# A change to a kernel

A Trainium2 kernel in raw Bass. Each change is traced through the code before it is run; then its result is given, and at the end why.

## The kernel

This version passes the check below. Parts that the changes do not touch are left out, as marked.

~~~python
from contextlib import ExitStack
import concourse.bass as bass
from concourse import mybir
ALU = mybir.AluOpType
ACT = mybir.ActivationFunctionType
AXX = mybir.AxisListType.X
F32 = mybir.dt.float32
# ... lines 8 to 13 stand in the diff
DT = 64
HID = 1024
KT = D // P
HH = H // KT
NP = H // 2
DE = DH + 1
NT = 2
TC = NT * P
NCH = NB * S // TC
CB = TC // S
NI = NT * KT
NJ = HID // P
# ... lines 26 to 29 left out
CHAIN = 3 + 3 * NEWTON
ROOT_SEED = 0x5F3759DF
WCOL = {w: 512 * n for n, w in enumerate(["k0", "q0", "v0", "o0", "k1", "q1", "v1", "o1"])}
WCOL["gate"], WCOL["hid"], WCOL["out"] = 4096, 4096 + 2 * HID, 4096 + 4 * HID
WBLK = 512
NWB = (4096 + 6 * HID) // WBLK
# ... lines 36 to 45 stand in the diff
        eng.wait_ge(s, count)
def build(nc, a, out):
    ctx = ExitStack()
    with ctx:
        def sb(name, shape, dt=F32):
            return ctx.enter_context(nc.sbuf_tensor(name, shape, dt))
        def sem(name):
            return ctx.enter_context(nc.semaphore(name))
        ps = ctx.enter_context(nc.psum_tensor("ps", [P, 8, 512], F32))
        mod_dram = nc.dram_tensor("mod_rows_dram", [NB, 2 * D], F32, kind="Internal").ap()
        w_stage = sb("w_stage", [P, NSTAGE, WBLK])
        w_hi = sb("w_hi", [P, NWB * WBLK], F32R)
        w_lo = sb("w_lo", [P, NWB * WBLK], F32R)
        ident = sb("ident", [P, P])
        seq_sel = sb("seq_sel", [S, P], F32R)
        mask_u8 = sb("mask_u8", [S, S], U8)
# ... lines 62 to 84 stand in the diff
        probs_T = sb("probs_T", [P, 2, 4 * P])
        inv_sum = sb("inv_sum", [P, H])
        o_row = sb("o_row", [P, NT, D])
# ... lines 88 to 98 stand in the diff
        root = sb("root", [P, 3, NT])
        root_i = sb("root_i", [P, NT], I32)
        root_a = sb("root_a", [P, NT])
        root_b = sb("root_b", [P, NT])
# ... lines 103 to 115 stand in the diff
        ident_ready, v_ones_set = sem("ident_ready"), sem("v_ones_set")
        sel_ready, mask_ready = sem("sel_ready"), sem("mask_ready")
# ... lines 118 to 124 stand in the diff
        scores_ready, max_ready, max_clamped = sem("scores_ready"), sem("max_ready"), sem("max_clamped")
        shifted_ready, probs_ready = sem("shifted_ready"), sem("probs_ready")
        pT_ready, pT_copied = sem("pT_ready"), sem("pT_copied")
        pv_ready, inv_ready, o_ready = sem("pv_ready"), sem("inv_ready"), sem("o_ready")
        oT_ready, o_hi_ready, o_lo_ready = sem("oT_ready"), sem("o_hi_ready"), sem("o_lo_ready")
# ... lines 130 to 136 stand in the diff
        xs_gb_ready = [sem(f"xs_gb_ready{n}") for n in range(2)]
        ff_hi_ready, ff_lo_ready = sem("ff_hi_ready"), sem("ff_lo_ready")
        gu_ready, tanh_ready, gate_ready = sem("gu_ready"), sem("tanh_ready"), sem("gate_ready")
        h_ready, h_hi_ready, h_lo_ready = sem("h_ready"), sem("h_hi_ready"), sem("h_lo_ready")
        acc_ready, res_ready = sem("acc_ready"), sem("res_ready")
        block = ctx.enter_context(nc.Block())
        CONSTS = (
# ... lines 144 to 151 stand in the diff
            return t.rearrange("p k (b s) -> p k b s", s=S)
        def mod_of(which, c):
            return modT[:, which, :, bass.ds(c * CB, CB)].unsqueeze(3).to_broadcast([P, KT, CB, S])
        def w_parts(name, k, c0, n, width=D):
            at = WCOL[name] + k * width + c0
            return w_hi[:, at:at + n], w_lo[:, at:at + n]
        @block.sync
        def _(sp):
            def load_w(n):
                wait(sp, w_hi_done, n - NSTAGE + 1)
# ... lines 162 to 178 stand in the diff
                for b in range(CB):
                    sp.dma_start(mod_tile[S * (b % 2):S * (b % 2) + S, b // 2, :],
                                 mod_dram[bass.ds(c * CB + b, 1)].rearrange("a n -> (a n)")
                                 .partition_broadcast(S)).then_inc(modtile_landed, 16)
# ... lines 183 to 295 stand in the diff
                wait(act, pT_ready, n - 1)
                act.activation(probs[:, i % 2, :], shifted[:, i % 2, :], ACT.Exp, scale=SCALE)\
                    .then_inc(probs_ready, 1)
# ... lines 299 to 303 left out
            def output_hi(c, l):
                act.wait_ge(oT_ready, 2 * c + l + 1)
                wait(act, y_ready, 2 * c + l)
                act.activation(o_hi[:], ps[:, OTB, :], ACT.Copy).then_inc(o_hi_ready, 1)
            def squares(src, n, waits, done):
                for s, count in waits:
                    wait(act, s, count)
                for t in range(NT):
                    ins = act.activation(sq_junk[:, t, :], src(t), ACT.Square,
                                         accum_out=sumsq[:, n, t:t + 1])
                ins.then_inc(done, 1)
# ... lines 315 to 319 left out
            def hidden_hi(f, j):
                act.wait_ge(h_ready, NJ * f + j + 1)
                act.activation(h_hi[:, j % 2, :], h_T[:, j % 2, :], ACT.Copy).then_inc(h_hi_ready, 1)
            def hidden(f, j):
# ... lines 324 to 371 stand in the diff
            dve.tensor_scalar(mask_neg[:], mask_u8[:].unsqueeze(1).to_broadcast([S, HH, S]), -BIG,
                              None, ALU.mult).then_inc(mask_ready, 1)
            dve.wait_ge(ident_ready, 1)
            dve.tensor_copy(seq_sel[:].rearrange("q (a r) -> q a r", a=2),
                            ident[0:S, 0:S].unsqueeze(1).to_broadcast([S, 2, S])).then_inc(sel_ready, 1)
# ... lines 377 to 379 left out
            dve.tensor_tensor(mod_rows[:, 0:D], ps[0:NB, 0, D:2 * D], bc_rows[:, D:2 * D], ALU.add)\
                .then_inc(mod_chain, 1)
            dve.wait_ge(mod_chain, 2)
            dve.scalar_tensor_tensor(out=mod_rows[:, 0:D], in0=mod_rows[:, 0:D], scalar=1.0,
                                     in1=rms_rows[:], op0=ALU.add, op1=ALU.mult).then_inc(mod_chain, 1)
            dve.wait_ge(mod_ready, 2)
            dve.tensor_tensor(modT[:].rearrange("p w k b -> p (w k) b"),
# ... lines 387 to 414 stand in the diff
                dve.wait_ge(max_ready, n + 1)
                if l == 0:
                    dve.tensor_scalar(row_max[:], row_max[:], -BIG / 2, None, ALU.max)\
                        .then_inc(max_clamped, 1)
                    dve.wait_ge(max_clamped, NI * c + i + 1)
# ... lines 420 to 423 left out
            def norm_output(c, l, t):
# ... lines 425 to 434 left out
            def output_lo(c, l):
                dve.wait_ge(o_hi_ready, 2 * c + l + 1)
                dve.tensor_tensor(o_lo[:].rearrange("p t k s -> p (t k s)"), ps[:, OTB, :],
                                  o_hi[:].rearrange("p t k s -> p (t k s)"), ALU.subtract)\
                    .then_inc(o_lo_ready, 1)
# ... lines 440 to 458 left out
            def modulate_y(c):
                inverse_root(c, 0, y_squared, c + 1)
                dve.wait_ge(modtile_landed, 16 * CB * (c + 1))
                wait(dve, x1_ready, c)
                for t in range(NT):
                    ins = dve.scalar_tensor_tensor(out=y_mod[:, t, :], in0=ps[:, YB, D * t:D * t + D],
                                                   scalar=root[:, 0, t:t + 1], in1=mod_tile[:, t, 0:D],
                                                   op0=ALU.mult, op1=ALU.mult)
# ... lines 467 to 473 stand in the diff
            def norm_x(n, c):
                inverse_root(c, 1 + n, x_squared, 2 * c + n + 1)
                wait(dve, xsT_ready[n], c)
                for t in range(NT):
                    ins = dve.tensor_scalar(xs_row[n][:, t, :], (x1, x2)[n][:, t, :],
                                            root[:, 1 + n, t:t + 1], None, ALU.mult)
                ins.then_inc(xs_ready[n], 1)
            def gain_in(n, c):
                dve.wait_ge(xsT_ready[n], c + 1)
                wait(dve, xs_gb_ready[n], c)
                dve.tensor_tensor(by_seq(xs_g[n][:]),
                                  ps[:, XTB[n], :].rearrange("p (k b s) -> p k b s", k=KT, s=S),
                                  mod_of(2 * n, c), ALU.mult).then_inc(xs_g_ready[n], 1)
            def ff_input_lo(f):
                dve.wait_ge(ff_hi_ready, f + 1)
                dve.tensor_tensor(ff_lo[:], xs_gb[1][:], ff_hi[:], ALU.subtract).then_inc(ff_lo_ready, 1)
            def hidden(f, j):
                if f is None:
                    return
                n = NJ * f + j
# ... lines 494 to 566 stand in the diff
                terms = [(x[i], y[j]) for x, y in pairs for i, j in ((0, 0), (0, 1), (1, 0))]
                for n, (x, y) in enumerate(terms):
                    mm = pe.matmul(dst, x, y, start=first and n == 0, stop=last and n == len(terms) - 1,
# ... lines 570 to 591 stand in the diff
                t, m = divmod(i, KT)
# ... lines 593 to 607 stand in the diff
                n = NI * (2 * c + l) + i
                pe.wait_ge(probs_ready, n + 1)
                wait(pe, pT_copied, n)
                for j in range(4):
                    mm = pe.transpose(ps[:, PT, P * j:P * j + P], probs[:, i % 2, P * j:P * j + P], ident[:])
                mm.then_inc(pT_ready, 1)
# ... lines 614 to 628 stand in the diff
                for t in range(NT):
                    for k in range(KT):
                        at = P * (KT * t + k)
                        mm = pe.transpose(ps[:, OTB, at:at + P], o_row[:, t, P * k:P * k + P], ident[:])
                mm.then_inc(oT_ready, 1)
            def output_product(c, l):
# ... lines 635 to 637 left out
                for t in range(NT):
                    mm = split_product(ps[:, YB, D * t:D * t + D],
# ... lines 640 to 643 left out
            def transpose_normed(n, c):
                pe.wait_ge(xs_ready[n], c + 1)
                for k in range(KT):
                    for t in range(NT):
                        at = TC * k + P * t
                        mm = pe.transpose(ps[:, XTB[n], at:at + P], xs_row[n][:, t, P * k:P * k + P], ident[:])
                mm.then_inc(xsT_ready[n], 1)
            def hidden(f, j):
# ... lines 652 to 657 left out
                for n, name in enumerate(("gate", "hid")):
                    mm = split_product(ps[:, GU[j % 2], TC * n:TC * n + TC],
# ... lines 660 to 664 left out
            def hidden_out(f, j):
# ... lines 666 to 670 left out
                for t in range(NT):
                    rows = slice(P * t, P * t + P)
                    mm = split_product(ps[:, ACC, D * t:D * t + D],
                                       [((h_hi[:, j % 2, rows], h_lo[:, j % 2, rows]),
                                         w_parts("out", j, 0, D))],
# ... lines 676 to 725 stand in the diff
    from concourse.bass_utils import run_bass_kernel_spmd
# ... lines 727 to 735 left out
    arrays = {
# ... lines 737 to 741 left out
        "bc": np.asarray(inputs["L0_cond_bc"]),
        "rms": np.asarray(inputs["L0_cond_rms_scale"]),
# ... lines 744 to 750 stand in the diff
    aps = {n: nc.dram_tensor(f"in_{n}", v.shape, mybir.dt.from_np(v.dtype), kind="ExternalInput").ap()
# ... lines 752 to 756 left out
~~~

## The check

Each version is built for the chip and then run in the instruction-level simulator with its race detector on. The run must end, and the outputs must be finite and agree with the reference within bounds. A version can fail by a data race, a semaphore race, a deadlock, NaN or inf, wrong values, a read of memory that it has not written, or a refusal by the build. The simulator fills memory that was never written with NaN and refuses most reads of bytes that still belong to an earlier tile.

## Change 1, to the kernel above

~~~diff
--- before.py
+++ after.py
@@ -8,6 +8,7 @@
 F32R = mybir.dt.float32r
 I32 = mybir.dt.int32
 U8 = mybir.dt.uint8
+BF16 = mybir.dt.bfloat16
 P = 128
 NB, S, D = 32, 64, 256
 H, DH = 16, 16
@@ -36,10 +37,11 @@
 NSTAGE = 3
 GU = (0, 1)
 ACC = 2
-SC, PT = 3, 4
-OB = (5, 6)
-QB, KB, VB = 6, 7, 5
-OTB, YB = 7, 5
+SC = (3, 4)
+PT = 5
+OB = (6, 7)
+KB, QB, VB = 7, 6, 5
+OTB, YB = 5, 7
 XTB = (6, 0)
 def wait(eng, s, count):
     if not (isinstance(count, int) and count <= 0):
@@ -62,23 +64,18 @@
         mask_neg = sb("mask_neg", [S, HH, S], F32R)
         condT = sb("condT", [DT, NB])
         condT_silu = sb("condT_silu", [DT, NB])
-        wcT = sb("wcT", [DT, 2 * D])
-        bc_rows = sb("bc_rows", [NB, 2 * D])
-        rms_rows = sb("rms_rows", [NB, D])
-        mod_rows = sb("mod_rows", [NB, 2 * D])
-        modw = sb("modw", [DT, 4, D])
         modb = sb("modb", [P, 4 * KT])
         modT = sb("modT", [P, 4, KT, NB])
         x_T = sb("x_T", [P, KT, TC])
         x_row = sb("x_row", [P, NT, D])
-        in_hi = sb("in_hi", [P, KT, TC], F32R)
-        in_lo = sb("in_lo", [P, KT, TC], F32R)
+        in_hi = [sb(f"in_hi{l}", [P, KT, TC], F32R) for l in range(2)]
+        in_lo = [sb(f"in_lo{l}", [P, KT, TC], F32R) for l in range(2)]
         ff_hi = sb("ff_hi", [P, KT, TC], F32R)
         ff_lo = sb("ff_lo", [P, KT, TC], F32R)
-        q_T = sb("q_T", [P, KT, TC])
-        k_T = sb("k_T", [P, KT, TC])
-        k_diag = sb("k_diag", [P, KT, HH, TC])
-        v_pairs = sb("v_pairs", [P, NT, 2, NP, 2 * DE])
+        q_T = [sb(f"q_T{l}", [P, KT, TC]) for l in range(2)]
+        k_T = [sb(f"k_T{l}", [P, KT, TC]) for l in range(2)]
+        k_diag = [sb(f"k_diag{l}", [P, KT, HH, TC]) for l in range(2)]
+        v_pairs = [sb(f"v_pairs{l}", [P, NT, 2, NP, 2 * DE]) for l in range(2)]
         row_max = sb("row_max", [P, HH])
         shifted = sb("shifted", [P, 2, HH * S])
         probs = sb("probs", [P, 2, HH * S])
@@ -88,11 +85,10 @@
         o_hi = sb("o_hi", [P, NT, KT, P], F32R)
         o_lo = sb("o_lo", [P, NT, KT, P], F32R)
         mod_tile = sb("mod_tile", [P, NT, 2 * D])
-        x_shift = sb("x_shift", [P, NT, D])
         y_mod = sb("y_mod", [P, NT, D])
         x1 = sb("x1", [P, NT, D])
         x2 = sb("x2", [P, NT, D])
-        sq_junk = sb("sq_junk", [P, NT, D])
+        sq_junk = sb("sq_junk", [P, NT, D], BF16)
         sumsq = sb("sumsq", [P, 3, NT])
         mean_sq = sb("mean_sq", [P, NT])
         root_bits = sb("root_bits", [P, NT], I32)
@@ -103,13 +99,19 @@
         xs_row = [sb(f"xs_row{n}", [P, NT, D]) for n in range(2)]
         xs_g = [sb(f"xs_g{n}", [P, KT, TC]) for n in range(2)]
         xs_gb = [sb(f"xs_gb{n}", [P, KT, TC]) for n in range(2)]
-        gate_t = sb("gate_t", [P, 2, TC])
-        gate_s = sb("gate_s", [P, TC])
-        h_T = sb("h_T", [P, 2, TC])
+        gate_t = w_stage[:, 0, :].rearrange("p (j s) -> p j s", j=2)
+        h_T = w_stage[:, 1, :].rearrange("p (j s) -> p j s", j=2)
+        gate_s = w_stage[:, 2, 0:TC]
         h_hi = sb("h_hi", [P, 2, TC], F32R)
         h_lo = sb("h_lo", [P, 2, TC], F32R)
+        sum_next = sb("sum_next", [P, NT, D])
         res_sum = sb("res_sum", [P, NT, D])
         res = sb("res", [P, NT, D])
+        wcT = x2[0:DT].rearrange("p t f -> p (t f)")
+        bc_rows = sum_next[0:NB].rearrange("p t f -> p (t f)")
+        mod_rows = res_sum[0:NB].rearrange("p t f -> p (t f)")
+        rms_rows = res[0:NB, 0, :]
+        modw = [t[0:DT, k, :] for t in (xs_g[1], xs_gb[1]) for k in range(KT)]
         w_landed = [sem(f"w_landed{n}") for n in range(NSTAGE)]
         w_hi_done, w_lo_done = sem("w_hi_done"), sem("w_lo_done")
         consts_landed, pool_set = sem("consts_landed"), sem("pool_set")
@@ -118,7 +120,8 @@
         silu_ready, mod_ready = sem("silu_ready"), sem("mod_ready")
         mod_chain, modT_done, mod_stored = sem("mod_chain"), sem("modT_done"), sem("mod_stored")
         xT_landed, xrow_landed, modtile_landed = sem("xT_landed"), sem("xrow_landed"), sem("modtile_landed")
-        kdiag_landed, res_stored = sem("kdiag_landed"), sem("res_stored")
+        kdiag_landed = [sem(f"kdiag_landed{l}") for l in range(2)]
+        res_stored = sem("res_stored")
         in_hi_ready, in_lo_ready = sem("in_hi_ready"), sem("in_lo_ready")
         k_ready, q_ready, v_ready = sem("k_ready"), sem("q_ready"), sem("v_ready")
         k_copied, q_copied, v_copied = sem("k_copied"), sem("q_copied"), sem("v_copied")
@@ -130,7 +133,8 @@
         y_ready = sem("y_ready")
         y_squared, x_squared, newton = sem("y_squared"), sem("x_squared"), sem("newton")
         shift_ready, y_mod_ready = sem("shift_ready"), sem("y_mod_ready")
-        x1_ready, x2_ready, res_sum_ready = sem("x1_ready"), sem("x2_ready"), sem("res_sum_ready")
+        x1_ready, x2_ready = sem("x1_ready"), sem("x2_ready")
+        sum_ready, sum_moved = sem("sum_ready"), sem("sum_moved")
         xs_ready = [sem(f"xs_ready{n}") for n in range(2)]
         xsT_ready = [sem(f"xsT_ready{n}") for n in range(2)]
         xs_g_ready = [sem(f"xs_g_ready{n}") for n in range(2)]
@@ -144,8 +148,8 @@
             (condT[:], a["condT"]), (wcT[:], a["wcT"]), (mask_u8[:], a["mask"]),
             (bc_rows[:], a["bc"].partition_broadcast(NB)),
             (rms_rows[:], a["rms"].partition_broadcast(NB)),
-            (modw[:, 0, :], a["g1wT"]), (modw[:, 1, :], a["b1wT"]),
-            (modw[:, 2, :], a["g2wT"]), (modw[:, 3, :], a["b2wT"]),
+            (modw[0], a["g1wT"]), (modw[1], a["b1wT"]),
+            (modw[2], a["g2wT"]), (modw[3], a["b2wT"]),
             (modb[:], a["modb"]),
         )
         def by_seq(t):
@@ -162,17 +166,12 @@
                 wait(sp, w_lo_done, n - NSTAGE + 1)
                 sp.dma_start(w_stage[:, n % NSTAGE, :], a["weights"][:, n * WBLK:(n + 1) * WBLK])\
                     .then_inc(w_landed[n % NSTAGE], 16)
-            for n in range(NSTAGE):
-                load_w(n)
-            for dst, src in CONSTS:
-                sp.dma_start(dst, src).then_inc(consts_landed, 16)
-            for n in range(NSTAGE, NWB):
-                load_w(n)
-            def loads(c):
+            def tokens(c):
                 wait(sp, in_lo_ready, 2 * c - 1)
                 sp.dma_start(x_T[:], a["xT"][bass.ds(c, 1)].rearrange("a p k s -> (a p) k s"))\
                     .then_inc(xT_landed, 16)
-                wait(sp, shift_ready, c)
+            def rows(c):
+                wait(sp, x1_ready, c)
                 sp.dma_start(x_row[:], a["x"][bass.ds(c, 1)].rearrange("a t p f -> (a p) t f"))\
                     .then_inc(xrow_landed, 16)
                 wait(sp, y_mod_ready, c)
@@ -183,113 +182,138 @@
             def keys(c, l):
                 sp.wait_ge(k_copied, 2 * c + l + 1)
                 for h in range(HH):
-                    rows = slice(DH * h, DH * h + DH)
-                    sp.dma_start(k_diag[rows, :, h, :], k_T[rows, :, :]).then_inc(kdiag_landed, 16)
-            def store(f):
-                sp.wait_ge(res_ready, f + 1)
-                sp.dma_start(out[bass.ds(f, 1)].rearrange("a t p f -> (a p) t f"), res[:])\
-                    .then_inc(res_stored, 16)
-            def turn(c):
-                loads(c)
-                keys(c, 0)
-                keys(c, 1)
+                    own = slice(DH * h, DH * h + DH)
+                    sp.dma_start(k_diag[l][own, :, h, :], k_T[l][own, :, :]).then_inc(kdiag_landed[l], 16)
+            def turn(c0, c1):
+                if c0 is not None:
+                    tokens(c0)
+                if c1 is not None:
+                    keys(c1, 1)
+                if c0 is not None:
+                    keys(c0, 0)
+                    rows(c0)
+            tokens(0)
+            for n in range(NSTAGE):
+                load_w(n)
+            for dst, src in CONSTS:
+                sp.dma_start(dst, src).then_inc(consts_landed, 16)
+            for n in range(NSTAGE, 8):
+                load_w(n)
+            keys(0, 0)
+            for n in range(8, 12):
+                load_w(n)
             sp.wait_ge(mod_stored, 16)
-            turn(0)
-            with sp.Fori(1, NCH) as c:
-                turn(c)
-                store(c - 1)
-            store(NCH - 1)
-            sp.wait_ge(res_stored, 16 * NCH)
+            rows(0)
+            for n in range(12, NWB):
+                load_w(n)
+            turn(1, 0)
+            turn(2, 1)
+            with sp.Fori(3, NCH) as c:
+                turn(c, c - 1)
+            turn(None, NCH - 1)
         @block.gpsimd
         def _(pool):
             pool.memset(ident[:], 0.0).then_inc(pool_set, 1)
-            pool.memset(k_diag[:], 0.0).then_inc(pool_set, 1)
-            pool.memset(v_pairs[:], 0.0).then_inc(pool_set, 1)
-            pool.wait_ge(pool_set, 3)
+            for l in range(2):
+                pool.memset(k_diag[l][:], 0.0).then_inc(pool_set, 1)
+                pool.memset(v_pairs[l][:], 0.0).then_inc(pool_set, 1)
+            pool.wait_ge(pool_set, 5)
             pool.affine_select(out=ident[:], in_=ident[:], compare_op=ALU.not_equal, fill=1.0,
                                base=0, pattern=[[-1, P]], channel_multiplier=1).then_inc(ident_ready, 1)
             pool.wait_ge(ident_ready, 1)
-            pool.memset(v_pairs[0:S, :, :, :, DH:DE], 1.0).then_inc(v_ones_set, 1)
-            pool.wait_ge(v_ones_set, 1)
-            pool.memset(v_pairs[S:P, :, :, :, DE + DH:2 * DE], 1.0).then_inc(v_ones_set, 1)
-            pool.wait_ge(v_ones_set, 2)
+            for l in range(2):
+                pool.memset(v_pairs[l][0:S, :, :, :, DH:DE], 1.0).then_inc(v_ones_set, 1)
+                pool.wait_ge(v_ones_set, 2 * l + 1)
+                pool.memset(v_pairs[l][S:P, :, :, :, DE + DH:2 * DE], 1.0).then_inc(v_ones_set, 1)
+                pool.wait_ge(v_ones_set, 2 * l + 2)
             pool.wait_ge(mod_chain, 3)
             pool.dma_start(mod_dram, mod_rows[:]).then_inc(mod_stored, 16)
             def shift_in(c):
                 pool.wait_ge(xrow_landed, 16 * (c + 1))
                 pool.wait_ge(modtile_landed, 16 * CB * (c + 1))
-                wait(pool, x1_ready, c)
-                pool.tensor_tensor(x_shift[:], x_row[:], mod_tile[:, :, D:2 * D], ALU.add)\
+                pool.tensor_tensor(x_row[:], x_row[:], mod_tile[:, :, D:2 * D], ALU.add)\
                     .then_inc(shift_ready, 1)
             def new_x1(c):
                 pool.wait_ge(y_mod_ready, c + 1)
                 pool.wait_ge(shift_ready, c + 1)
-                wait(pool, res_sum_ready, c)
+                wait(pool, sum_ready, c)
                 wait(pool, xs_ready[0], c)
-                pool.tensor_tensor(x1[:], y_mod[:], x_shift[:], ALU.add).then_inc(x1_ready, 1)
+                pool.tensor_tensor(x1[:], y_mod[:], x_row[:], ALU.add).then_inc(x1_ready, 1)
             def bias_in(n, c):
                 pool.wait_ge(xs_g_ready[n], c + 1)
-                wait(pool, in_hi_ready if n == 0 else ff_hi_ready, 2 * c if n == 0 else c)
+                wait(pool, (in_lo_ready, ff_lo_ready)[n], (2 * c, c)[n])
                 pool.tensor_tensor(by_seq(xs_gb[n][:]), by_seq(xs_g[n][:]), mod_of(2 * n + 1, c),
                                    ALU.add).then_inc(xs_gb_ready[n], 1)
             def sum_residuals(c):
                 pool.wait_ge(x2_ready, c + 1)
-                wait(pool, res_ready, c)
-                pool.tensor_tensor(res_sum[:], x1[:], x2[:], ALU.add).then_inc(res_sum_ready, 1)
+                wait(pool, sum_moved, c)
+                pool.tensor_tensor(sum_next[:], x1[:], x2[:], ALU.add).then_inc(sum_ready, 1)
+            def store(f):
+                pool.wait_ge(res_ready, f + 1)
+                pool.dma_start(out[bass.ds(f, 1)].rearrange("a t p f -> (a p) t f"), res[:])\
+                    .then_inc(res_stored, 16)
             def hidden_lo(f, j):
                 pool.wait_ge(h_hi_ready, NJ * f + j + 1)
                 pool.tensor_tensor(h_lo[:, j % 2, :], h_T[:, j % 2, :], h_hi[:, j % 2, :],
                                    ALU.subtract).then_inc(h_lo_ready, 1)
-            def turn(c, f):
+            def hidden(f, *js):
+                for j in js:
+                    if f is not None:
+                        hidden_lo(f, j)
+            def turn(c0, c1, f):
                 if f is not None:
                     bias_in(1, f)
-                if c is not None:
-                    shift_in(c)
-                for j in range(4):
-                    if f is not None:
-                        hidden_lo(f, j)
-                if c is not None:
-                    new_x1(c)
-                for j in range(4, 7):
-                    if f is not None:
-                        hidden_lo(f, j)
-                if c is not None:
-                    bias_in(0, c)
+                if c0 is not None:
+                    shift_in(c0)
+                hidden(f, 0)
+                if c1 is not None:
+                    sum_residuals(c1)
+                hidden(f, 1, 2)
+                if c0 is not None:
+                    hidden(f, 3)
+                    new_x1(c0)
+                    hidden(f, 4, 5)
+                    bias_in(0, c0)
+                    hidden(f, 6, 7)
+                else:
+                    hidden(f, 3, 4, 5, 6, 7)
                 if f is not None:
-                    hidden_lo(f, 7)
-                if c is not None:
-                    sum_residuals(c)
+                    store(f)
             pool.wait_ge(modT_done, 1)
-            turn(0, None)
-            with pool.Fori(1, NCH) as c:
-                turn(c, c - 1)
-            turn(None, NCH - 1)
+            turn(0, None, None)
+            turn(1, 0, None)
+            turn(2, 1, 0)
+            with pool.Fori(3, NCH) as c:
+                turn(c, c - 1, c - 2)
+            turn(None, NCH - 1, NCH - 2)
+            turn(None, None, NCH - 1)
+            pool.wait_ge(res_stored, 16 * NCH)
         @block.scalar
         def _(act):
             act.wait_ge(consts_landed, 16 * len(CONSTS))
             act.activation(condT_silu[:], condT[:], ACT.Silu).then_inc(silu_ready, 1)
-            for n in range(NWB):
-                act.wait_ge(w_landed[n % NSTAGE], 16 * (n // NSTAGE + 1))
-                act.activation(w_hi[:, n * WBLK:(n + 1) * WBLK], w_stage[:, n % NSTAGE, :], ACT.Copy)\
-                    .then_inc(w_hi_done, 1)
+            def weights_hi(*ns):
+                for n in ns:
+                    act.wait_ge(w_landed[n % NSTAGE], 16 * (n // NSTAGE + 1))
+                    act.activation(w_hi[:, n * WBLK:(n + 1) * WBLK], w_stage[:, n % NSTAGE, :], ACT.Copy)\
+                        .then_inc(w_hi_done, 1)
             def input_hi(c, l):
                 if l == 0:
                     act.wait_ge(xT_landed, 16 * (c + 1))
-                    wait(act, v_ready, 2 * c)
-                    wait(act, in_lo_ready, 2 * c)
+                    wait(act, v_ready, 2 * c - 1)
                 else:
                     act.wait_ge(xs_gb_ready[0], c + 1)
-                act.activation(in_hi[:], (x_T if l == 0 else xs_gb[0])[:], ACT.Copy)\
+                act.activation(in_hi[l][:], (x_T if l == 0 else xs_gb[0])[:], ACT.Copy)\
                     .then_inc(in_hi_ready, 1)
             def ff_input_hi(f):
                 act.wait_ge(xs_gb_ready[1], f + 1)
                 act.activation(ff_hi[:], xs_gb[1][:], ACT.Copy).then_inc(ff_hi_ready, 1)
             def copy_kq(c, l):
                 act.wait_ge(k_ready, 2 * c + l + 1)
-                wait(act, kdiag_landed, 16 * HH * (2 * c + l))
-                act.activation(k_T[:], ps[:, KB, :], ACT.Copy).then_inc(k_copied, 1)
+                wait(act, kdiag_landed[l], 16 * HH * c)
+                act.activation(k_T[l][:], ps[:, KB, :], ACT.Copy).then_inc(k_copied, 1)
                 act.wait_ge(q_ready, 2 * c + l + 1)
-                act.activation(q_T[:], ps[:, QB, :], ACT.Copy).then_inc(q_copied, 1)
+                act.activation(q_T[l][:], ps[:, QB, :], ACT.Copy).then_inc(q_copied, 1)
             def exponentials(c, l, i):
                 n = NI * (2 * c + l) + i
                 act.wait_ge(shifted_ready, n + 1)
@@ -324,48 +348,66 @@
                 if f is not None:
                     tanh(f, j)
                     hidden_hi(f, j)
-            def attention(c, l, f):
-                j = 7 * l
+            def attention(c, l):
                 exponentials(c, l, 0)
-                hidden(f, j)
+                exponentials(c, l, 1)
                 copy_pT(c, l, 0)
-                exponentials(c, l, 1)
+                exponentials(c, l, 2)
                 copy_pT(c, l, 1)
-                exponentials(c, l, 2)
+                exponentials(c, l, 3)
                 copy_pT(c, l, 2)
-                exponentials(c, l, 3)
-                if l == 0:
-                    hidden(f, 1)
                 copy_pT(c, l, 3)
-                if l == 0:
-                    hidden(f, 2)
-                output_hi(c, l)
-            def turn(c, f):
-                if c is not None:
-                    input_hi(c, 0)
-                    copy_kq(c, 0)
+            def turn(c0, c1, f):
+                if c0 is not None:
+                    input_hi(c0, 0)
+                if c1 is not None:
+                    copy_kq(c1, 1)
                 if f is not None:
                     ff_input_hi(f)
-                if c is None:
-                    for j in range(NJ):
-                        hidden(f, j)
-                    return
-                attention(c, 0, f)
+                if c0 is not None:
+                    copy_kq(c0, 0)
+                if c1 is not None:
+                    attention(c1, 1)
+                hidden(f, 0)
+                if c1 is not None:
+                    output_hi(c1, 1)
+                if c0 is not None:
+                    attention(c0, 0)
+                if c1 is not None:
+                    squares(lambda t: x2[:, t, :], 2, [(x2_ready, c1 + 1), (x_squared, 2 * c1 + 1)], x_squared)
+                hidden(f, 1)
+                if c0 is not None:
+                    output_hi(c0, 0)
+                hidden(f, 2)
+                if c0 is not None:
+                    squares(lambda t: ps[:, YB, D * t:D * t + D], 0,
+                            [(y_ready, 2 * c0 + 1), (x_squared, 2 * c0)], y_squared)
                 hidden(f, 3)
-                squares(lambda t: ps[:, YB, D * t:D * t + D], 0,
-                        [(y_ready, 2 * c + 1), (x_squared, 2 * c)], y_squared)
-                hidden(f, 4)
-                hidden(f, 5)
-                squares(lambda t: x1[:, t, :], 1, [(x1_ready, c + 1), (y_squared, c + 1)], x_squared)
-                hidden(f, 6)
-                input_hi(c, 1)
-                copy_kq(c, 1)
-                attention(c, 1, f)
-                squares(lambda t: x2[:, t, :], 2, [(x2_ready, c + 1), (x_squared, 2 * c + 1)], x_squared)
-            turn(0, None)
-            with act.Fori(1, NCH) as c:
-                turn(c, c - 1)
-            turn(None, NCH - 1)
+                if c0 is not None:
+                    squares(lambda t: x1[:, t, :], 1, [(x1_ready, c0 + 1), (y_squared, c0 + 1)], x_squared)
+                for j in range(4, NJ):
+                    hidden(f, j)
+                    if j == 5 and c0 is not None:
+                        input_hi(c0, 1)
+            weights_hi(0, 1, 2)
+            input_hi(0, 0)
+            weights_hi(3, 4, 5, 6, 7)
+            copy_kq(0, 0)
+            weights_hi(8, 9, 10, 11)
+            attention(0, 0)
+            output_hi(0, 0)
+            weights_hi(12, 13)
+            squares(lambda t: ps[:, YB, D * t:D * t + D], 0, [(y_ready, 1)], y_squared)
+            weights_hi(14, 15)
+            squares(lambda t: x1[:, t, :], 1, [(x1_ready, 1), (y_squared, 1)], x_squared)
+            input_hi(0, 1)
+            weights_hi(16, 17, 18, 19)
+            turn(1, 0, None)
+            turn(2, 1, 0)
+            with act.Fori(3, NCH) as c:
+                turn(c, c - 1, c - 2)
+            turn(None, NCH - 1, NCH - 2)
+            turn(None, None, NCH - 1)
         @block.vector
         def _(dve):
             dve.wait_ge(consts_landed, 16 * len(CONSTS))
@@ -387,28 +429,27 @@
                               ps[:, 1, 0:4 * KT * NB].rearrange("p (i b) -> p i b", b=NB),
                               modb[:].unsqueeze(2).to_broadcast([P, 4 * KT, NB]), ALU.add)\
                 .then_inc(modT_done, 1)
-            for n in range(NWB):
-                dve.wait_ge(w_hi_done, n + 1)
-                dve.tensor_tensor(w_lo[:, n * WBLK:(n + 1) * WBLK], w_stage[:, n % NSTAGE, :],
-                                  w_hi[:, n * WBLK:(n + 1) * WBLK], ALU.subtract).then_inc(w_lo_done, 1)
-            dve.wait_ge(modT_done, 1)
-            dve.wait_ge(v_ones_set, 2)
+            def weights_lo(*ns):
+                for n in ns:
+                    dve.wait_ge(w_hi_done, n + 1)
+                    dve.tensor_tensor(w_lo[:, n * WBLK:(n + 1) * WBLK], w_stage[:, n % NSTAGE, :],
+                                      w_hi[:, n * WBLK:(n + 1) * WBLK], ALU.subtract).then_inc(w_lo_done, 1)
             def input_lo(c, l):
                 dve.wait_ge(in_hi_ready, 2 * c + l + 1)
-                dve.tensor_tensor(in_lo[:], (x_T if l == 0 else xs_gb[0])[:], in_hi[:], ALU.subtract)\
+                dve.tensor_tensor(in_lo[l][:], (x_T if l == 0 else xs_gb[0])[:], in_hi[l][:], ALU.subtract)\
                     .then_inc(in_lo_ready, 1)
             def values(c, l):
                 dve.wait_ge(v_ready, 2 * c + l + 1)
                 for par in range(2):
                     for b in range(2):
                         ins = dve.tensor_copy(
-                            v_pairs[S * par:S * par + S, :, b, :, DE * par:DE * par + DH],
+                            v_pairs[l][S * par:S * par + S, :, b, :, DE * par:DE * par + DH],
                             ps[S * b:S * b + S, VB, :].rearrange("p (t j e d) -> p t j e d",
                                                                   t=NT, j=NP, e=2)[:, :, :, par, :])
                 ins.then_inc(v_copied, 1)
             def shift_scores(c, l, i):
                 n = NI * (2 * c + l) + i
-                scores = ps[:, SC, :].rearrange("p (h s) -> p h s", s=S)
+                scores = ps[:, SC[i % 2], :].rearrange("p (h s) -> p h s", s=S)
                 dve.wait_ge(scores_ready, n + 1)
                 wait(dve, shifted_ready, n)
                 dve.tensor_reduce(row_max[:], scores, AXX, ALU.max).then_inc(max_ready, 1)
@@ -467,7 +508,7 @@
                 ins.then_inc(y_mod_ready, 1)
             def new_x2(c):
                 dve.wait_ge(y_ready, 2 * c + 2)
-                wait(dve, res_sum_ready, c)
+                wait(dve, sum_ready, c)
                 wait(dve, xs_ready[1], c)
                 dve.tensor_tensor(x2[:].rearrange("p t f -> p (t f)"), ps[:, YB, :],
                                   x1[:].rearrange("p t f -> p (t f)"), ALU.add).then_inc(x2_ready, 1)
@@ -494,73 +535,105 @@
                 g, u = ps[:, GU[j % 2], 0:TC], ps[:, GU[j % 2], TC:2 * TC]
                 dve.wait_ge(tanh_ready, n + 1)
                 wait(dve, h_ready, n)
-                dve.scalar_tensor_tensor(out=gate_s[:], in0=gate_t[:, j % 2, :], scalar=1.0, in1=g,
+                dve.scalar_tensor_tensor(out=gate_s, in0=gate_t[:, j % 2, :], scalar=1.0, in1=g,
                                          op0=ALU.add, op1=ALU.mult).then_inc(gate_ready, 1)
                 dve.wait_ge(gate_ready, n + 1)
                 wait(dve, h_lo_ready, NJ * f + max(j - 1, 0))
-                dve.scalar_tensor_tensor(out=h_T[:, j % 2, :], in0=gate_s[:], scalar=0.5, in1=u,
+                dve.scalar_tensor_tensor(out=h_T[:, j % 2, :], in0=gate_s, scalar=0.5, in1=u,
                                          op0=ALU.mult, op1=ALU.mult).then_inc(h_ready, 1)
+            def move_sum(f):
+                if f is None:
+                    return
+                dve.wait_ge(sum_ready, f + 1)
+                wait(dve, res_ready, f)
+                dve.tensor_copy(res_sum[:], sum_next[:]).then_inc(sum_moved, 1)
             def result(f):
                 if f is None:
                     return
                 dve.wait_ge(acc_ready, f + 1)
-                dve.wait_ge(res_sum_ready, f + 1)
+                dve.wait_ge(sum_moved, f + 1)
                 wait(dve, res_stored, 16 * f)
                 dve.tensor_tensor(res[:].rearrange("p t f -> p (t f)"), ps[:, ACC, :],
                                   res_sum[:].rearrange("p t f -> p (t f)"), ALU.add).then_inc(res_ready, 1)
-            def attention(c, l, f):
-                shift_scores(c, l, 0)
-                hidden(f, 7 * l)
-                shift_scores(c, l, 1)
-                shift_scores(c, l, 2)
-                shift_scores(c, l, 3)
-                norm_output(c, l, 0)
-                if l == 0:
-                    hidden(f, 1)
-                norm_output(c, l, 1)
-                if l == 0:
-                    hidden(f, 2)
-                else:
-                    result(f)
-                output_lo(c, l)
-            def turn(c, f):
-                if c is not None:
-                    input_lo(c, 0)
+            def attention(c, l):
+                for i in range(NI):
+                    shift_scores(c, l, i)
+                for t in range(NT):
+                    norm_output(c, l, t)
+            def turn(c0, c1, f):
+                if c0 is not None:
+                    input_lo(c0, 0)
+                move_sum(f)
+                if c1 is not None:
+                    values(c1, 1)
                 if f is not None:
                     gain_in(1, f)
-                if c is not None:
-                    values(c, 0)
-                if f is not None:
                     ff_input_lo(f)
-                if c is None:
-                    for j in range(NJ):
-                        hidden(f, j)
-                    result(f)
-                    return
-                attention(c, 0, f)
+                if c0 is not None:
+                    values(c0, 0)
+                if c1 is not None:
+                    attention(c1, 1)
+                hidden(f, 0)
+                if c1 is not None:
+                    output_lo(c1, 1)
+                if c0 is not None:
+                    shift_scores(c0, 0, 0)
+                    shift_scores(c0, 0, 1)
+                if c1 is not None:
+                    new_x2(c1)
+                if c0 is not None:
+                    shift_scores(c0, 0, 2)
+                    shift_scores(c0, 0, 3)
+                    norm_output(c0, 0, 0)
+                    norm_output(c0, 0, 1)
+                if c1 is not None:
+                    norm_x(1, c1)
+                hidden(f, 1)
+                if c0 is not None:
+                    output_lo(c0, 0)
+                hidden(f, 2)
+                if c0 is not None:
+                    modulate_y(c0)
                 hidden(f, 3)
-                modulate_y(c)
                 hidden(f, 4)
+                if c0 is not None:
+                    norm_x(0, c0)
                 hidden(f, 5)
-                norm_x(0, c)
+                if c0 is not None:
+                    gain_in(0, c0)
+                    input_lo(c0, 1)
                 hidden(f, 6)
-                gain_in(0, c)
-                input_lo(c, 1)
-                values(c, 1)
-                attention(c, 1, f)
-                new_x2(c)
-                norm_x(1, c)
-            turn(0, None)
-            with dve.Fori(1, NCH) as c:
-                turn(c, c - 1)
-            turn(None, NCH - 1)
+                hidden(f, 7)
+                result(f)
+            weights_lo(0, 1, 2)
+            input_lo(0, 0)
+            weights_lo(3, 4, 5, 6, 7)
+            dve.wait_ge(modT_done, 1)
+            dve.wait_ge(v_ones_set, 4)
+            values(0, 0)
+            weights_lo(8, 9, 10, 11)
+            attention(0, 0)
+            output_lo(0, 0)
+            weights_lo(12, 13)
+            modulate_y(0)
+            weights_lo(14, 15)
+            norm_x(0, 0)
+            gain_in(0, 0)
+            input_lo(0, 1)
+            weights_lo(16, 17, 18, 19)
+            turn(1, 0, None)
+            turn(2, 1, 0)
+            with dve.Fori(3, NCH) as c:
+                turn(c, c - 1, c - 2)
+            turn(None, NCH - 1, NCH - 2)
+            turn(None, None, NCH - 1)
         @block.tensor
         def _(pe):
             pe.wait_ge(consts_landed, 16 * len(CONSTS))
             pe.wait_ge(silu_ready, 1)
             pe.matmul(ps[0:NB, 0, :], condT_silu[:], wcT[:], start=True, stop=True).then_inc(mod_ready, 1)
             for i in range(4 * KT):
-                mm = pe.matmul(ps[:, 1, NB * i:NB * i + NB], modw[:, i // KT, P * (i % KT):P * (i % KT) + P],
+                mm = pe.matmul(ps[:, 1, NB * i:NB * i + NB], modw[i // KT][:, P * (i % KT):P * (i % KT) + P],
                                condT[:], start=True, stop=True)
             mm.then_inc(mod_ready, 1)
             def split_product(dst, pairs, first=True, last=True):
@@ -570,22 +643,25 @@
                                    skip_group_check=True)
                 return mm
             def project(c, l):
+                g = 2 * c + l
                 w = "k0 q0 v0".split() if l == 0 else "k1 q1 v1".split()
                 pe.wait_ge(w_lo_done, WCOL[w[2]] // WBLK + 1)
-                pe.wait_ge(in_lo_ready, 2 * c + l + 1)
-                xs = [(in_hi[:, k, :], in_lo[:, k, :]) for k in range(KT)]
-                for name, b, done in ((w[0], KB, k_ready), (w[1], QB, q_ready)):
+                pe.wait_ge(in_lo_ready, g + 1)
+                xs = [(in_hi[l][:, k, :], in_lo[l][:, k, :]) for k in range(KT)]
+                for name, b, copied, done in ((w[0], KB, k_copied, k_ready), (w[1], QB, q_copied, q_ready)):
+                    wait(pe, copied, g)
+                    if name == "k1":
+                        pe.wait_ge(y_mod_ready, c + 1)
                     for m in range(KT):
                         mm = split_product(ps[:, b, TC * m:TC * m + TC],
                                            [(w_parts(name, k, P * m, P), xs[k]) for k in range(KT)],
                                            first=m == 0)
                     mm.then_inc(done, 1)
-                if l == 0:
-                    wait(pe, x2_ready, c)
+                wait(pe, v_copied, g)
                 for t in range(NT):
                     rows = slice(P * t, P * t + P)
                     mm = split_product(ps[:, VB, D * t:D * t + D],
-                                       [((in_hi[:, k, rows], in_lo[:, k, rows]), w_parts(w[2], k, 0, D))
+                                       [((in_hi[l][:, k, rows], in_lo[l][:, k, rows]), w_parts(w[2], k, 0, D))
                                         for k in range(KT)], first=t == 0)
                 mm.then_inc(v_ready, 1)
             def scores(c, l, i):
@@ -593,15 +669,16 @@
                 n = NI * (2 * c + l) + i
                 if i == 0:
                     pe.wait_ge(q_copied, 2 * c + l + 1)
-                    pe.wait_ge(kdiag_landed, 16 * HH * (2 * c + l + 1))
-                wait(pe, shifted_ready, n)
+                    pe.wait_ge(kdiag_landed[l], 16 * HH * (c + 1))
+                wait(pe, shifted_ready, n - 1)
+                out_bank = SC[i % 2]
                 if l == 0:
-                    pe.matmul(ps[:, SC, :], seq_sel[:], mask_neg[:].rearrange("q h s -> q (h s)"),
+                    pe.matmul(ps[:, out_bank, :], seq_sel[:], mask_neg[:].rearrange("q h s -> q (h s)"),
                               start=True, stop=False, skip_group_check=True)
                 for b in range(2):
                     at = S * (2 * t + b)
-                    mm = pe.matmul(ps[S * b:S * b + S, SC, :], q_T[:, m, at:at + S],
-                                   k_diag[:, m, :, at:at + S], start=l == 1, stop=True,
+                    mm = pe.matmul(ps[S * b:S * b + S, out_bank, :], q_T[l][:, m, at:at + S],
+                                   k_diag[l][:, m, :, at:at + S], start=l == 1, stop=True,
                                    skip_group_check=True)
                 mm.then_inc(scores_ready, 1)
             def transpose_probs(c, l, i):
@@ -614,15 +691,15 @@
             def weigh_values(c, l, i):
                 t, m = divmod(i, KT)
                 n = NI * (2 * c + l) + i
-                if i == 0:
-                    pe.wait_ge(v_copied, 2 * c + l + 1)
                 pe.wait_ge(pT_copied, n + 1)
+                if l == 0 and i == KT:
+                    wait(pe, x2_ready, c)
                 for j in range(4):
                     pair = 4 * m + j
                     for b in range(2):
                         mm = pe.matmul(ps[S * b:S * b + S, OB[t], 2 * DE * pair:2 * DE * (pair + 1)],
                                        probs_T[:, i % 2, P * j + S * b:P * j + S * b + S],
-                                       v_pairs[:, t, b, pair, :], start=True, stop=True)
+                                       v_pairs[l][:, t, b, pair, :], start=True, stop=True)
                 mm.then_inc(pv_ready, 1)
             def transpose_output(c, l):
                 pe.wait_ge(o_ready, NT * (2 * c + l + 1))
@@ -676,50 +753,66 @@
                                        first=j == 0 and t == 0, last=j == NJ - 1)
                 if j == NJ - 1:
                     mm.then_inc(acc_ready, 1)
-            def attention(c, l, f):
-                scores(c, l, 0)
-                hidden(f, 7 * l)
-                for i in range(1, NI):
-                    scores(c, l, i)
-                    transpose_probs(c, l, i - 1)
-                    weigh_values(c, l, i - 1)
-                if l == 0:
-                    hidden(f, 1)
-                transpose_probs(c, l, NI - 1)
-                weigh_values(c, l, NI - 1)
-                if l == 0:
-                    hidden(f, 2)
-                else:
-                    hidden_out(f, NJ - 1)
-                transpose_output(c, l)
-                if l == 0:
-                    hidden(f, 3)
-                output_product(c, l)
-            def turn(c, f):
-                if c is not None:
-                    project(c, 0)
+            def attention_rest(c, l, projected):
+                pe.wait_ge(q_copied, projected)
+                pe.wait_ge(k_copied, projected)
+                pe.wait_ge(v_copied, projected)
+                transpose_probs(c, l, 0)
+                scores(c, l, 2)
+                weigh_values(c, l, 0)
+                transpose_probs(c, l, 1)
+                scores(c, l, 3)
+                weigh_values(c, l, 1)
+                transpose_probs(c, l, 2)
+                weigh_values(c, l, 2)
+                transpose_probs(c, l, 3)
+                weigh_values(c, l, 3)
+            def turn(c0, c1, f):
+                if c1 is not None:
+                    project(c1, 1)
                 if f is not None:
                     transpose_normed(1, f)
-                if c is None:
-                    for j in range(NJ):
-                        hidden(f, j)
-                    hidden_out(f, NJ - 1)
-                    return
-                attention(c, 0, f)
+                if c0 is not None:
+                    project(c0, 0)
+                if c1 is not None:
+                    scores(c1, 1, 0)
+                    scores(c1, 1, 1)
+                    attention_rest(c1, 1, 2 * c1 + (2 if c0 is None else 3))
+                hidden(f, 0)
+                if c1 is not None:
+                    transpose_output(c1, 1)
+                if c0 is not None:
+                    scores(c0, 0, 0)
+                    scores(c0, 0, 1)
+                if c1 is not None:
+                    output_product(c1, 1)
+                if c0 is not None:
+                    attention_rest(c0, 0, 2 * c0 + 1)
+                hidden(f, 1)
+                if c0 is not None:
+                    transpose_output(c0, 0)
+                hidden(f, 2)
+                if c0 is not None:
+                    output_product(c0, 0)
+                hidden(f, 3)
                 hidden(f, 4)
                 hidden(f, 5)
+                if c0 is not None:
+                    transpose_normed(0, c0)
                 hidden(f, 6)
-                transpose_normed(0, c)
-                project(c, 1)
-                attention(c, 1, f)
-            pe.wait_ge(modT_done, 1)
-            pe.wait_ge(mod_chain, 3)
+                hidden(f, 7)
+                hidden_out(f, NJ - 1)
             pe.wait_ge(mask_ready, 1)
             pe.wait_ge(sel_ready, 1)
-            turn(0, None)
-            with pe.Fori(1, NCH) as c:
-                turn(c, c - 1)
-            turn(None, NCH - 1)
+            pe.wait_ge(mod_chain, 3)
+            pe.wait_ge(modT_done, 1)
+            turn(0, None, None)
+            turn(1, 0, None)
+            turn(2, 1, 0)
+            with pe.Fori(3, NCH) as c:
+                turn(c, c - 1, c - 2)
+            turn(None, NCH - 1, NCH - 2)
+            turn(None, None, NCH - 1)
 def kernel(**inputs):
     import numpy as np
     import concourse.bacc as bacc
@@ -744,7 +837,7 @@
         "g1wT": T("L1_cond_g1w"), "b1wT": T("L1_cond_b1w"),
         "g2wT": T("L1_cond_g2w"), "b2wT": T("L1_cond_b2w"),
         "modb": np.concatenate([cols("L1_cond_" + n) for n in ("g1b", "b1b", "g2b", "b2b")], axis=1),
-        "mask": np.asarray(inputs["mask_SxS_bk1"]).view(np.uint8),
+        "mask": np.asarray(inputs["mask_SxS_bk1"]),
     }
     arrays = {n: np.ascontiguousarray(v) for n, v in arrays.items()}
     nc = bacc.Bacc("TRN2", target_bir_lowering=False, num_devices=1)
~~~

### Trace

1. Diff in order.
- BF16 name. Banks: SC=(3,4), PT=5, OB=(6,7), K/Q/V=7/6/5, OTB=5, YB=7; XTB stays (6,0).
- SBUF: `in_hi/lo`, `q_T`, `k_T`, `k_diag`, `v_pairs` doubled per layer; `x_shift` gone; `sq_junk` bf16; `sum_next` added; setup tensors alias `x2`, `sum_next`, `res_sum`, `res`, `xs_g[1]`, `xs_gb[1]`; gate and hidden buffers alias `w_stage`.
- Semaphores: `kdiag_landed[l]`, `sum_ready`, `sum_moved`.
- sync: new order, store removed. gpsimd: in-place shift, `sum_next`, store. scalar, vector, tensor: weights interleaved with chunk 0, and three-chunk turns (c, c-1, c-2).
- Host: the mask loses `.view(np.uint8)`.

2. Space, bytes per partition. `w_stage` 6144, `w_hi`+`w_lo` 81920: 88064. ident 512, seq_sel 512, mask_u8 64, mask_neg 2048: 91200. cond tensors 256, modb 32, modT 1024: 92512. x_T, x_row 4096: 96608. in_hi/lo 8192, ff 4096: 108896. q_T, k_T 8192: 117088. k_diag 2*16384: 149856. v_pairs 2*4352: 158560. row_max 32; shifted, probs, probs_T 12288; inv_sum 64; o_row 2048: 172992. o_hi/lo 4096, mod_tile 4096: 181184. y_mod, x1, x2 6144, sq_junk 1024: 188352. Root tensors 88: 188440. xs lists 12288: 200728. h_hi/lo 4096, three sums 6144: 210968. About 208 KiB is 212992, so roughly 2 KB remains. It fits.

3. Do aliases hold live data? NWB = 10240/512 = 20, so the last stage loads 17, 18, 19 fill slots 2, 0, 1. The first tanh into slot 0 follows PE `hidden(0,0)`, whose input `ff_lo` comes from DVE after `weights_lo(16, 17, 18, 19)`. `mod_rows` shares `res_sum`: the first `move_sum(0)` needs sum_ready 1, hence x2, y_mod and modtile_landed, which sync issues after `sp.wait_ge(mod_stored, 16)`. `modw` slices are [64,256]; xs_g[1] is first written in turn(2,1,0), long after those matmuls. `wcT` is [64,512] and is consumed before x2. `bc_rows` and `rms_rows` are read before mod_chain 3. All operands start at partition 0.

4. Startup deadlock? Sync issues tokens(0), loads 0-2, constants, loads 3-7, keys(0,0), loads 8-11, rows(0), the rest. Act does hi 0-2, input_hi(0,0), hi 3-7, copy_kq(0,0). PE project(0,0) needs w_lo_done 3, supplied before DVE input_lo. k_copied 1 releases keys and load 8. Load 12 follows rows(0), which needs only the pool store of mod rows. Load 19 needs w_lo_done 17, after gain_in(0,0), which needs nothing later from sync. It progresses. `o0` is block 3 and o_lo_ready 1 comes after lo 11; project(0,1) waits for 7.

5. Initialisation of k_diag against the key DMAs: PE waits sel_ready, which follows ident_ready, which follows `pool.wait_ge(pool_set, 5)`. k_ready, k_copied and keys come after. v_pairs ones are closed by `dve.wait_ge(v_ones_set, 4)`.

6. Middle turn c=4, PE project(3,1), g=7. K to bank 7 waits k_copied 7 and y_mod_ready 4; modulate_y(3) waits for the squares, so both YB readers are done. Q to bank 6: XTB[0] was read by gain_in(0,3), which precedes in_lo_ready 8. V to bank 5 waits v_copied 7; the preceding OTB contents were consumed on the way to in_lo_ready 8. project(4,0), g=8, waits each copy at 8: banks 7, 6 and 5 are free in turn.

7. Do probabilities or PV overwrite the just projected banks? `attention_rest(3, 1, 9)` waits q, k and v copied at 9, which is 2*4+1. Act does both copy_kq before attention and DVE does both values before attention, so it is reachable. The removed v_copied wait is replaced here. In the drain turn, projected is 2*7+2=16, the final count.

8. Scores with two banks: n waits shifted_ready n-1, meaning shift n-2, the last user of that bank, has finished. For n=32 (chunk 4, layer 0) it needs 31, done inside attention(3,1). Indices 28..31 then 32..35 preserve order. Two score groups never share a bank.

9. Bank 7 in attention(4,0): output_product(3,1) put Y there. `wait(pe, x2_ready, c)` at i == 2 asks for 4. DVE runs shifts 0 and 1, then new_x2(3), and PE has issued output_product before attention_rest; weigh 0 and 1 go to bank 6. No cycle and no overwrite. Bank 6 was read by norm_output(3,1), covered by o_ready in transpose_output.

10. Layer buffers: k_T[l] waits kdiag_landed[l] at 128*c, so each key batch lands before the next issues on that semaphore. The DMA overwriting k_diag[l] follows k_ready of the next chunk; PE matmuls complete in order, so its old scores are finished. The same holds for q_T and v_pairs. in_hi[0] waits v_ready 2c-1, project(c-1,0). in_hi[1] follows transpose_normed(0,c), later on PE than project(c-1,1).

11. Residual pipeline: sum_residuals(c1) waits sum_moved c1. In turn(2,1,0), move_sum(0) gives 1 and sum_residuals(1) wants 1. The final turns supply moves 6 and 7. x1 overwrite waits sum_ready c, hence x2_ready c; x2 overwrite waits sum_ready c and xs_ready[1]. x_row reload waits x1_ready c, covering both in-place shift and sum.

12. Interlock among pool, Act and DVE at f=2, c0=4: pool new_x1 sits after hidden_lo 3; DVE modulate_y comes before hidden 3, so y_mod arrives. Act squares x1 after hidden 3; DVE norm_x after hidden 4 requires h_lo 3 before it. PE transposes after hidden 5, DVE gains after 5, pool bias after 5, Act input_hi after 5. Every chain advances.

13. Newton counts: call order remains y(c), x1(c), x2(c), then y(c+1), now across turns. The body of inverse_root is left out, but the sequence is unchanged. Squares waits keep the same chain: y(4) waits x_squared 8, x2(3) produces 8. bf16 affects only junk; sumsq stays fp32, and ScalarE computes in FP32 internally.

14. Store on gpsimd: same dtypes, legal for that queue. result(f) waits res_stored 16*f, so one transfer is in flight; the tail waits 128. Bank 0 for XTB[1] follows hidden_out(f-1,7), after DVE finished gate values.

15. The mask array now takes its own dtype. Its dtype is not in the printed lines; if boolean, `from_np` must map it to a byte. The printed lines do not decide this.

16. Weighed: no failing order, bank overlap or space shortage emerges. The riskiest new access is PV into bank 7 over Y, closed by `wait(pe, x2_ready, c)` together with `attention_rest`'s copy waits. The residual risk is the mask dtype and the narrow space margin. The forecast is a pass.

Verdict before the run: it passes the check (chance of passing: 80 in 100).

### Result

The version passed the check.

## Why change 1 passed

A near version failed with a data race:

~~~text
RaceCondition: Single-core race (core 0)
READ(v_pairs0) without proper synchronization with prior op WRITE(v_pairs0) which is Pool instruction #12, but this READ is only synchronized with Pool instructions through #11.
Prior Instruction I-281 :  PL Memset wait:S[ident_ready]>=1 out=[dt.float32@v_pairs0_set+16:[[1088, 64], [34, 32]]] mode=Const constant=1065353216  update:S[v_ones_set]++1
Current Instruction I-2385 :  PE Matmult wait:S[pT_copied]>=1 out=[dt.float32@ps_set+3072:[[4096, 64], [1, 34]]] in=[dt.float32@v_pairs0_set:[[1088, 128], [1, 34]], dt.float32@probs_T_set:[[1024, 128], [1, 64]]] start_tensor_calc=True stop_tensor_calc=True tile_size=(128, 64) tile_position=(0, 0) 
~~~

From that version to this one:

~~~diff
--- before.py
+++ after.py
@@ -609,4 +609,6 @@
             input_lo(0, 0)
             weights_lo(3, 4, 5, 6, 7)
+            dve.wait_ge(modT_done, 1)
+            dve.wait_ge(v_ones_set, 4)
             values(0, 0)
             weights_lo(8, 9, 10, 11)
~~~

The rule comes from the message: a read must be ordered after an earlier write to the same bytes. Pool writes the ones columns with `pool.memset(v_pairs[l][0:S, :, :, :, DH:DE], 1.0)`. `values` writes other columns, 0 to 15 and 17 to 32, so it does not order them by itself. The reader is PE in `weigh_values`, which waits on no Pool semaphore for the ones.

The order is indirect. DVE runs `dve.wait_ge(v_ones_set, 4)` before `values(0, 0)`, whose last copy increments `v_copied`. PE waits for it in `attention_rest`. PE's other early ties to Pool, such as `sel_ready`, rest on `ident_ready`. That precedes the ones but follows the zero memsets, because `pool.wait_ge(pool_set, 5)` stands before the `affine_select` that increments `ident_ready`.

The near version lacks the two DVE waits. Its message pairs I-281, a Pool Memset of 1.0 (1065353216) at `v_pairs0_set+16` that waits for `ident_ready`, with Matmult I-2385, synchronized with Pool only through #11 where #12 is needed. The `v_ones_set` line closes this. The `modT_done` line is likely not needed for it, as PE waits for `modT_done` itself before its first turn; removing it alone was not run. The kernel before the change was protected by `dve.wait_ge(v_ones_set, 2)` ahead of its turns.

The trace in hindsight. The forecast was right. Step 5 decided the point that the near version breaks: it closes the ones with `dve.wait_ge(v_ones_set, 4)`, though it omits the link through `v_copied` to PE. Step 8 is false in "Two score groups never share a bank": `SC[i % 2]` puts groups 0 and 2 in bank 3 and groups 1 and 3 in bank 4. They share in turn, kept apart by `wait(pe, shifted_ready, n - 1)`. The space sum recounts to 210968 bytes, about 1,800 below about 212,800. Step 13 leaned on the left-out `inverse_root`, and step 15 on the mask's unseen dtype. The pass settles the space and mask doubts for this build and simulator, and settles nothing about the chip.

To carry over. When a prologue is reordered so that a consumer starts earlier, follow each one-time initialisation from its writer to the first reader on another engine. Check that the wait carrying it, here on a third engine, still stands before that engine's increment.
